# A change to a kernel

A Trainium2 kernel in Tile. Each change is traced through the code before it is run; then its result is given, and at the end why.

## The inputs

From the reference program:

~~~python
kernel_name = 'mk_prb_d1_jaxref_r4_5f4b47'
~~~

The reference program's inputs, by name, type and shape:

~~~text
L0_attn_x: float32 [4, 512, 512]
L0_attn_W_in: float32 [512, 512]
L0_attn_W_out: float32 [512, 512]
L0_attn_decay: float32 [512]
L0_attn_bias: float32 [512]
L0_ffn_wg_router: float32 [32, 512]
L0_ffn_w_gate: float32 [32, 512, 352]
L0_ffn_w_up: float32 [32, 512, 352]
L0_ffn_w_down: float32 [32, 352, 512]
L0_ffn_ws_gate: float32 [512, 704]
L0_ffn_ws_up: float32 [512, 704]
L0_ffn_ws_down: float32 [704, 512]
~~~

## The kernel

This version passes the check below.

~~~python
from contextlib import ExitStack
import concourse.bass as bass
import concourse.tile as tile
from concourse import mybir
from concourse._compat import with_exitstack
from concourse.bass import ds
from concourse.masks import make_identity
F32 = mybir.dt.float32
F32R = mybir.dt.float32r
F16 = mybir.dt.float16
I32 = mybir.dt.int32
U32 = mybir.dt.uint32
AF = mybir.ActivationFunctionType
ALU = mybir.AluOpType
AX = mybir.AxisListType
PSUM = bass.MemoryType.PSUM
DRAM = bass.MemoryType.DRAM
P = 128
T = 2048
D = 512
KD = 4
E = 32
F = 352
FS = 704
TOPK = 6
CAP = 768
NB = 4
TB = 512
NT = 16
NPAIR = NT * TOPK
FAST = [
    364, 366, 368, 370, 372, 374, 376, 378, 380, 382, 384, 384, 384, 384, 392, 392,
    396, 398, 400, 402, 406, 408, 412, 412, 418, 422, 426, 432, 438, 444, 454, 480,
]
OFF = [sum(FAST[:r]) for r in range(E)]
NROW = sum(FAST)
ABLK = 4
SLOW = 256
CAP2 = CAP - SLOW
SBLK = CAP2 // P
assert min(FAST) >= SLOW and max(FAST) <= ABLK * P and FAST == sorted(FAST)
MAIN = 384
FCH = [(0, 128), (128, 128), (256, 96)]
WA, WT, WD = KD * 512, KD * 192, 3 * D
@with_exitstack
def moe_attn_kernel(ctx, tc, x, wmoe, watt, wrt, decay, bias, ranks, out):
    nc = tc.nc
    dram = ctx.enter_context(tc.tile_pool(name="dram", bufs=1, space=DRAM))
    xn_d = dram.tile([T, D], F32, name="xn_d")
    xth_d = dram.tile([NB, P, KD * TB], F32, name="xth_d")
    xtl_d = dram.tile([NB, P, KD * TB], F32, name="xtl_d")
    base_d = dram.tile([T, D], F32, name="base_d")
    y_d = dram.tile([NROW, D], F32, name="y_d")
    y2_d = dram.tile([E * CAP2, D], F32, name="y2_d")
    const = ctx.enter_context(tc.tile_pool(name="const", bufs=1))
    psum = ctx.enter_context(tc.tile_pool(name="psum", bufs=1, space=PSUM))
    def bank(name, tag, bufs):
        return psum.tile([P, 512], F32, name=name, tag=tag, bufs=bufs)
    def const_iota(name, shape, pattern, mult, dt=F32):
        t = const.tile(shape, dt, name=name)
        nc.gpsimd.iota(
            t, pattern, base=0, channel_multiplier=mult,
            allow_small_or_imprecise_dtypes=True,
        )
        return t
    ident = const.tile([P, P], F32, name="ident")
    make_identity(nc, ident)
    iota_b = const_iota("iota_b", [P, P], [[1, P]], 0, F16)
    iota_e = const_iota("iota_e", [P, E], [[1, E]], 0)
    tokid = const_iota("tokid", [P, NT], [[P, NT]], 1)
    idx_tab = const.tile([P, E * ABLK], I32, name="idx_tab")
    order_i = const.tile([1, E], I32, name="order_i")
    over_i = const.tile([1, 1], I32, name="over_i")
    e6 = const.tile([P, NT, TOPK], F32, name="e6")
    pos6 = const.tile([P, NT, TOPK], F32, name="pos6")
    yrow = const.tile([P, NPAIR], I32, name="yrow")
    wk = const.tile([P, NPAIR], F32, name="wk")
    yrow2 = const.tile([P, NPAIR], I32, name="yrow2")
    wk2 = const.tile([P, NPAIR], F32, name="wk2")
    def split(hi, lo, src, hi_eng=None):
        (hi_eng or nc.scalar.copy)(hi, src)
        nc.vector.tensor_tensor(lo, src, hi.bitcast(F32), ALU.subtract)
    def mm3(ps, terms):
        seq = []
        for lh, ll, rh, rl in terms:
            seq += [(lh, rh), (lh, rl), (ll, rh)]
        for i, (l, r) in enumerate(seq):
            nc.tensor.matmul(ps, l, r, start=i == 0, stop=i == len(seq) - 1)
    sm = ctx.enter_context(tc.tile_pool(name="sm", bufs=1))
    ep = ctx.enter_context(tc.tile_pool(name="ep", bufs=1))
    def t8(name, tag, dt=F32R):
        n = WA * (2 if dt == F16 else 1)
        return ep.tile([P, n], dt, name=name, tag=tag, bufs=2)
    def t6(name, tag, dt=F32R, bufs=2):
        n = WD * (2 if dt == F16 else 1)
        return ep.tile([P, n], dt, name=name, tag=tag, bufs=bufs)
    def t2(name, tag, dt=F32, bufs=2):
        return ep.tile([P, 512], dt, name=name, tag=tag, bufs=bufs)
    def four(name, tag6, tag2, bufs2):
        a, b = t6(f"{name}a", tag6), t2(f"{name}b", tag2, F32R, bufs2)
        return [a[:, 0:512], a[:, 512:1024], a[:, 1024:1536], b], (a, b)
    wr_raw = t6("wr_raw", "dr", F32, 1)[:, 0 : KD * E].rearrange("p (k e) -> p k e", e=E)
    nc.sync.dma_start(wr_raw, wrt)
    wr2 = sm.tile([P, KD, 2 * E], F32R, name="wr2")
    split(wr2[:, :, 0:E], wr2[:, :, E : 2 * E], wr_raw)
    xth, xtl, xs = [], [], []
    for j in range(4):
        xj = t2(f"x{j}", "xe", bufs=6)
        nc.sync.dma_start(xj, x[ds(j * P, P), :])
        xs.append(xj)
    for i in range(4):
        xg = t6(f"xg{i}", ("dh", "dl")[i % 2], F32).rearrange("p (t d) -> p t d", t=3)
        j = 4 + 3 * i
        nc.sync.dma_start(xg, x[ds(j * P, 3 * P), :].rearrange("(t p) d -> p t d", p=P))
        xs += [xg[:, t] for t in range(3)]
    wh, wl = [], []
    for i in range(2):
        ra, rb = t6(f"wra{i}", "dr", F32, 1), t2(f"wrb{i}", "seg")
        nc.sync.dma_start(ra, watt[i][:, 0:1536])
        nc.sync.dma_start(rb, watt[i][:, 1536:2048])
        tags = ("hh", "s") if i == 0 else ("hl", "h")
        h, ht = four(f"wah{i}", *tags, 2)
        l, lt = four(f"wal{i}", *tags, 2)
        for hi, lo, src in zip(ht, lt, (ra, rb)):
            nc.scalar.copy(hi, src)
            nc.gpsimd.tensor_tensor(lo, src, hi.bitcast(F32), ALU.subtract)
        wh.append(h)
        wl.append(l)
    logits = sm.tile([P, NT, E], F32, name="logits")
    m8 = sm.tile([P, NT, 8], F32, name="m8")
    i8 = sm.tile([P, NT, 8], U32, name="i8")
    for b in range(NB):
        mv = sm.tile([P, 4, 2], F32, name=f"mv{b}", tag="mv", bufs=2)
        for t in range(4):
            j = 4 * b + t
            st = sm.tile([P, 6], F32, name=f"st{j}", tag="st", bufs=4)
            nc.vector.bn_stats(st, xs[j])
            nc.vector.bn_aggr(mv[:, t, :], st)
        ln = sm.tile([P, 6, 4], F32, name=f"ln{b}", tag="ln", bufs=2)
        ve, sd, r0, rr, rs, nb = (ln[:, i] for i in range(6))
        nc.vector.tensor_scalar(ve, mv[:, :, 1], 1e-5, None, ALU.add)
        nc.scalar.activation(sd, ve, AF.Sqrt)
        nc.vector.reciprocal(r0, sd)
        nc.vector.tensor_tensor(rr, r0, r0, ALU.mult)
        nc.vector.tensor_tensor(rr, rr, ve, ALU.mult)
        nc.vector.tensor_scalar(rr, rr, -0.5, 1.5, ALU.mult, ALU.add)
        nc.vector.tensor_tensor(rs, r0, rr, ALU.mult)
        nc.vector.scalar_tensor_tensor(nb, mv[:, :, 0], -1.0, rs, ALU.mult, ALU.mult)
        tags = ("xh", "xl") if b < 2 else ("gh", "gl")
        xh = t8(f"xh{b}", tags[0]).rearrange("p (k t) -> p k t", k=KD)
        xl = t8(f"xl{b}", tags[1]).rearrange("p (k t) -> p k t", k=KD)
        xth.append(xh)
        xtl.append(xl)
        lg = bank(f"lg{b}", "y", 2)
        for t in range(4):
            j = 4 * b + t
            xn = t2(f"xn{j}", ("ysb", "acc")[t % 2], bufs=3)
            nc.scalar.activation(
                xn, xs[j], AF.Identity, bias=nb[:, t : t + 1], scale=rs[:, t : t + 1]
            )
            nc.sync.dma_start(xn_d[ds(j * P, P), :], xn)
            ps = bank(f"pt{j}", *(("xt", 2), ("gu", 4))[t % 2])
            for k in range(KD):
                nc.tensor.transpose(
                    ps[:, k * P : (k + 1) * P], xn[:, k * P : (k + 1) * P], ident
                )
            psv = ps.rearrange("p (k t) -> p k t", k=KD)
            tt = slice(t * P, (t + 1) * P)
            split(xh[:, :, tt], xl[:, :, tt], psv)
            for k in range(KD):
                nc.tensor.matmul(
                    lg[:, t * 64 : t * 64 + 64], xh[:, k, tt], wr2[:, k, :],
                    start=k == 0, stop=False,
                )
                nc.tensor.matmul(
                    lg[:, t * 64 : t * 64 + E], xl[:, k, tt], wr2[:, k, 0:E],
                    start=False, stop=k == KD - 1,
                )
        nc.vector.tensor_reduce(
            logits[:, 4 * b : 4 * b + 4, :],
            lg[:, 0:256].rearrange("p (t h e) -> p t e h", t=4, h=2),
            AX.X,
            ALU.add,
        )
    iota_r = t8("iota_r", "gr", F16)[:, 0 : P * 24].rearrange("p (b c) -> p b c", c=24)
    nc.gpsimd.iota(
        iota_r, [[1, P], [0, 24]], base=0, channel_multiplier=0,
        allow_small_or_imprecise_dtypes=True,
    )
    tri_i = sm.tile([P, P], F32, name="tri_i")
    nc.gpsimd.iota(
        tri_i, [[1, P]], base=0, channel_multiplier=-1,
        allow_small_or_imprecise_dtypes=True,
    )
    tri = sm.tile([P, P], F16, name="tri")
    nc.vector.tensor_scalar(tri, tri_i, 0.0, None, ALU.is_gt)
    ones = sm.tile([P, P], F16, name="ones")
    nc.vector.memset(ones, 1.0)
    pcol = sm.tile([P, 1], I32, name="pcol")
    nc.gpsimd.iota(pcol, [[0, 1]], base=0, channel_multiplier=1)
    pei = sm.tile([P, 2], I32, name="pei")
    nc.vector.tensor_single_scalar(pei[:, 0:1], pcol, E - 1, ALU.bitwise_and)
    nc.vector.tensor_single_scalar(pei[:, 1:2], pcol, 5, ALU.logical_shift_right)
    pef = sm.tile([P, 2], F32, name="pef")
    nc.vector.tensor_copy(pef, pei)
    peh = sm.tile([P, 1], F16, name="peh")
    nc.vector.tensor_copy(peh, pei[:, 0:1])
    kc_r = sm.tile([E, 1], F32, name="kc_r")
    nc.sync.dma_start(kc_r, ranks)
    def t_sel(name):
        t = ep.tile([P, WT], F32, name=name, tag="tr", bufs=1)
        return t.rearrange("p (j k e) -> p j k e", k=TOPK, e=E)
    oh = t8("oh", "gr", F16)[:, 0 : NPAIR * E].rearrange(
        "p (j k e) -> p j k e", k=TOPK, e=E
    )
    mask = sm.tile([P, NT, E], F16, name="mask")
    tot = sm.tile([P, E], F16, name="tot")
    nc.vector.memset(tot, 0.0)
    tab_ps = bank("tab_ps", "gu", 4)
    for b in range(NB):
        bs_ = slice(4 * b, 4 * b + 4)
        for j in range(4 * b, 4 * b + 4):
            nc.vector.max(m8[:, j, :], logits[:, j, :])
            nc.vector.max_index(i8[:, j, :], m8[:, j, :], logits[:, j, :])
        nc.vector.tensor_copy(e6[:, bs_], i8[:, bs_, 0:TOPK])
        nc.vector.tensor_tensor(
            oh[:, bs_].rearrange("p j k e -> p (j k) e"),
            e6[:, bs_].rearrange("p j k -> p (j k)").unsqueeze(2).to_broadcast([P, 24, E]),
            iota_e.unsqueeze(1).to_broadcast([P, 24, E]),
            ALU.is_equal,
        )
        with nc.allow_low_precision("small integers"):
            nc.vector.tensor_reduce(
                mask[:, bs_], oh[:, bs_].rearrange("p j k e -> p j e k"), AX.X, ALU.add
            )
        pos_ps = bank(f"pos{b}", "y", 2)
        seq = [(slice(0, 4), ones, tot)]
        for t in range(4):
            seq.append((slice(t, t + 1), tri, mask[:, 4 * b + t]))
            if t < 3:
                seq.append((slice(t + 1, 4), ones, mask[:, 4 * b + t]))
        for i, (o, l, r) in enumerate(seq):
            n = o.stop - o.start
            nc.tensor.matmul(
                pos_ps[:, o.start * E : o.stop * E].rearrange("p (j e) -> p j e", e=E),
                l, r.unsqueeze(1).to_broadcast([P, n, E]),
                start=i == 0, stop=i == len(seq) - 1, skip_group_check=True,
            )
        with nc.allow_low_precision("small integers"):
            tb = sm.tile([P, E], F16, name=f"tb{b}", tag="tb", bufs=2)
            nc.vector.tensor_reduce(
                tb, mask[:, bs_].rearrange("p j e -> p e j"), AX.X, ALU.add
            )
            nc.vector.tensor_tensor(tot, tot, tb, ALU.add)
        sel = t_sel(f"sel{b}")
        nc.vector.tensor_tensor(
            sel, oh[:, bs_],
            pos_ps[:, 0 : 4 * E].rearrange("p (j e) -> p j e", e=E)
            .unsqueeze(2).to_broadcast([P, 4, TOPK, E]),
            ALU.mult,
        )
        nc.vector.tensor_reduce(
            pos6[:, bs_].rearrange("p j k -> p (j k)"),
            sel.rearrange("p j k e -> p (j k) e"), AX.X, ALU.add,
        )
        ci = sm.tile([P, 3, 24], I32, name=f"ci{b}", tag="ci", bufs=2)
        nc.vector.tensor_copy(ci[:, 0], pos6[:, bs_].rearrange("p j k -> p (j k)"))
        nc.vector.tensor_single_scalar(ci[:, 1], ci[:, 0], 7, ALU.logical_shift_right)
        nc.vector.tensor_single_scalar(ci[:, 2], ci[:, 0], P - 1, ALU.bitwise_and)
        cf = sm.tile([P, 24], F32, name=f"cf{b}", tag="cf", bufs=2)
        nc.vector.tensor_copy(cf, ci[:, 1])
        cab = sm.tile([P, 2, 24], F16, name=f"cab{b}", tag="cab", bufs=2)
        nc.vector.scalar_tensor_tensor(
            cab[:, 0], cf, float(E), e6[:, bs_].rearrange("p j k -> p (j k)"),
            ALU.mult, ALU.add,
        )
        nc.vector.tensor_copy(cab[:, 1], ci[:, 2])
        ohs, ohb = [], t6(f"ohb{b}", "dr", F16, 1).rearrange("p (c b) -> p c b", c=24)
        for i in range(2):
            o = t6(f"oh{i}_{b}", "g3", F16)[:, 0 : P * 24]
            o = o.rearrange("p (b c) -> p b c", c=24)
            nc.vector.tensor_tensor(
                o, iota_r, cab[:, i].unsqueeze(1).to_broadcast([P, P, 24]), ALU.is_equal
            )
            ohs.append(o)
        for t in range(4):
            j = 4 * b + t
            cs = slice(t * TOPK, (t + 1) * TOPK)
            nc.scalar.mul(
                ohb[:, cs], ohs[1].rearrange("p b c -> p c b")[:, cs], tokid[:, j : j + 1]
            )
            for k in range(TOPK):
                nc.tensor.matmul(
                    tab_ps[:, 0:P], ohs[0][:, :, t * TOPK + k], ohb[:, t * TOPK + k],
                    start=j == 0 and k == 0, stop=j == NT - 1 and k == TOPK - 1,
                )
    tabt = sm.tile([P, P], F16, name="tabt")
    nc.vector.tensor_copy(tabt, tab_ps[:, 0:P])
    tot4 = sm.tile([P, ABLK, E], F16, name="tot4")
    nc.vector.tensor_copy(tot4, tot.unsqueeze(1).to_broadcast([P, ABLK, E]))
    cnt_ps = bank("cnt_ps", "xt", 2)
    nc.tensor.matmul(
        cnt_ps[:, 0:2], tot4.rearrange("p a e -> p (a e)"), ones[:, 0:2],
        start=True, stop=False, skip_group_check=True,
    )
    nc.tensor.matmul(
        cnt_ps[:, E : 2 * E], ones, tot, start=False, stop=True, skip_group_check=True
    )
    key_c = sm.tile([P, 1], F32, name="key_c")
    nc.vector.scalar_tensor_tensor(
        key_c, pef[:, 0:1], 1.0 / 64, cnt_ps[:, 0:1], ALU.mult, ALU.add
    )
    key_f = sm.tile([P, E], F32, name="key_f")
    nc.vector.scalar_tensor_tensor(
        key_f, iota_e, 1.0 / 64, cnt_ps[:, E : 2 * E], ALU.mult, ALU.add
    )
    less = sm.tile([P, E], F32, name="less")
    nc.vector.tensor_scalar(less, key_f, key_c, None, ALU.is_lt)
    rank_c = sm.tile([P, 1], F32, name="rank_c")
    nc.vector.tensor_reduce(rank_c, less, AX.X, ALU.add)
    more = sm.tile([P, E], F16, name="more")
    nc.vector.tensor_scalar(more, key_f, key_c, None, ALU.is_gt)
    pc = sm.tile([P, 1], F32, name="pc")
    nc.vector.scalar_tensor_tensor(
        pc, rank_c, float(ABLK), pef[:, 1:2], ALU.mult, ALU.add
    )
    perm = sm.tile([P, P], F16, name="perm")
    nc.vector.tensor_scalar(perm, iota_b, pc, None, ALU.is_equal)
    rt_ps = bank("rt_ps", "xt", 2)
    nc.tensor.matmul(
        rt_ps[:, 0:P], tabt, perm, start=True, stop=False, skip_group_check=True
    )
    nc.tensor.matmul(
        rt_ps[0:E, P : P + E], peh[0:E].to_broadcast([E, E]), perm[0:E, 0:P:ABLK],
        start=False, stop=False, skip_group_check=True,
    )
    nc.tensor.matmul(
        rt_ps[:, P + E : P + 2 * E], ones[0:E], more[0:E],
        start=False, stop=True, skip_group_check=True,
    )
    nc.vector.tensor_copy(order_i, rt_ps[0:1, P : P + E])
    nc.vector.tensor_copy(idx_tab, rt_ps[:, 0:P])
    r_of = sm.tile([E, E], F32, name="r_of")
    nc.vector.tensor_scalar(
        r_of, rt_ps[0:E, P + E : P + 2 * E], pef[0:E, 0:1], None, ALU.is_equal
    )
    kc_ps = bank("kc_ps", "xt", 2)
    nc.tensor.matmul(
        kc_ps[:, 0:E], kc_r.to_broadcast([E, P]), r_of, start=True, stop=True
    )
    kc = sm.tile([P, E], F32, name="kc")
    nc.vector.tensor_copy(kc, kc_ps[:, 0:E])
    oc_i = sm.tile([1, 2, E], I32, name="oc_i")
    nc.vector.tensor_copy(oc_i[:, 0], kc[0:1])
    nc.vector.tensor_single_scalar(oc_i[:, 1], oc_i[:, 0], 511, ALU.bitwise_and)
    oc_f = sm.tile([1, E], F32, name="oc_f")
    nc.vector.tensor_copy(oc_f, oc_i[:, 1])
    over = sm.tile([1, E], F32, name="over")
    nc.vector.tensor_tensor(over, cnt_ps[0:1, E : 2 * E], oc_f, ALU.is_gt)
    over1 = sm.tile([1, 1], F32, name="over1")
    nc.vector.tensor_reduce(over1, over, AX.X, ALU.max)
    nc.vector.tensor_copy(over_i, over1)
    kc6 = sm.tile([P, NPAIR], F32, name="kc6")
    for b in range(NB):
        bs_ = slice(4 * b, 4 * b + 4)
        sel = t_sel(f"selk{b}")
        nc.gpsimd.tensor_tensor(
            sel.rearrange("p j k e -> p (j k) e"),
            oh[:, bs_].rearrange("p j k e -> p (j k) e"),
            kc.unsqueeze(1).to_broadcast([P, 24, E]),
            ALU.mult,
        )
        nc.vector.tensor_reduce(
            kc6[:, 24 * b : 24 * b + 24],
            sel.rearrange("p j k e -> p (j k) e"), AX.X, ALU.add,
        )
    oc6 = ep.tile([P, 512], I32, name="oc6", tag="seg", bufs=2)[:, 0 : 3 * NPAIR].rearrange("p (i c) -> p i c", i=3)
    nc.vector.tensor_copy(oc6[:, 0], kc6)
    nc.vector.tensor_single_scalar(oc6[:, 1], oc6[:, 0], 9, ALU.logical_shift_right)
    nc.vector.tensor_single_scalar(oc6[:, 2], oc6[:, 0], 511, ALU.bitwise_and)
    of6 = t2("of6", "seg")[:, 0 : 2 * NPAIR].rearrange("p (i c) -> p i c", i=2)
    nc.vector.tensor_copy(of6, oc6[:, 1:3])
    pos, exp6 = (t.rearrange("p j k -> p (j k)") for t in (pos6, e6))
    in1 = sm.tile([P, NPAIR], F32, name="in1")
    nc.vector.tensor_tensor(in1, pos, of6[:, 1], ALU.is_lt)
    in2 = sm.tile([P, NPAIR], F32, name="in2")
    nc.vector.scalar_tensor_tensor(in2, pos, float(CAP), in1, ALU.is_lt, ALU.subtract)
    stp = sm.tile([P, NPAIR], F32, name="stp")
    nc.vector.tensor_tensor(stp, pos, in1, ALU.mult)
    nc.vector.tensor_tensor(yrow, of6[:, 0], stp, ALU.add)
    nc.vector.scalar_tensor_tensor(stp, pos, float(SLOW), in2, ALU.subtract, ALU.mult)
    nc.vector.scalar_tensor_tensor(yrow2, exp6, float(CAP2), stp, ALU.mult, ALU.add)
    sh_l = t2("sh_l", "seg").rearrange("p (j e) -> p j e", e=E)
    nc.vector.tensor_tensor(
        sh_l, logits, m8[:, :, 0:1].to_broadcast([P, NT, E]), ALU.subtract
    )
    ex = sh_l
    nc.scalar.activation(ex, sh_l, AF.Exp)
    zs = sm.tile([P, NT], F32, name="zs")
    nc.vector.tensor_reduce(zs, ex, AX.X, ALU.add)
    nc.vector.reciprocal(zs, zs)
    s6 = sm.tile([P, NT, TOPK], F32, name="s6")
    nc.vector.tensor_tensor(
        s6, m8[:, :, 0:TOPK], m8[:, :, 0:1].to_broadcast([P, NT, TOPK]), ALU.subtract
    )
    nc.scalar.activation(s6, s6, AF.Exp)
    nc.vector.tensor_tensor(
        s6, s6, zs.unsqueeze(2).to_broadcast([P, NT, TOPK]), ALU.mult
    )
    ws = sm.tile([P, NT], F32, name="ws")
    nc.vector.tensor_reduce(ws, s6, AX.X, ALU.add)
    nc.vector.tensor_scalar(ws, ws, 1e-20, None, ALU.add)
    nc.vector.reciprocal(ws, ws)
    nc.vector.tensor_tensor(
        s6, s6, ws.unsqueeze(2).to_broadcast([P, NT, TOPK]), ALU.mult
    )
    for w, i in ((wk, in1), (wk2, in2)):
        nc.vector.tensor_tensor(w, s6.rearrange("p j k -> p (j k)"), i, ALU.mult)
    dec = sm.tile([P, KD], F32, name="dec")
    nc.sync.dma_start(dec, decay)
    dsg = sm.tile([P, KD], F32, name="dsg")
    nc.scalar.activation(dsg, dec, AF.Sigmoid)
    dsg1 = sm.tile([P, KD], F32, name="dsg1")
    nc.vector.tensor_scalar(dsg1, dsg, -1.0, 1.0, ALU.mult, ALU.add)
    bias_b = sm.tile([P, D], F32, name="bias_b")
    nc.sync.dma_start(bias_b, bias.to_broadcast([P, D]))
    for b in range(NB):
        sth, _ = four(f"sth{b}", "dh", "ysb", 3)
        stl, _ = four(f"stl{b}", "dl", "xe", 6)
        for ec in range(KD):
            es = slice(ec * P, (ec + 1) * P)
            ps = bank(f"pin{b}{ec}", "gu", 4)
            mm3(ps, [
                (wh[0][k][:, es], wl[0][k][:, es], xth[b][:, k, :], xtl[b][:, k, :])
                for k in range(KD)
            ])
            st = t2(f"seg{b}{ec}", "seg", bufs=2)
            nc.scalar.mul(st, ps, dsg1[:, ec : ec + 1])
            nc.vector.tensor_tensor_scan(
                st, dsg[:, ec : ec + 1].to_broadcast([P, TB]), st, 0.0, ALU.mult, ALU.add
            )
            nc.scalar.copy(sth[ec], st)
            nc.gpsimd.tensor_tensor(stl[ec], st, sth[ec].bitcast(F32), ALU.subtract)
        for h, d in ((xth, xth_d), (xtl, xtl_d)):
            nc.sync.dma_start(d[b], h[b].rearrange("p k t -> p (k t)").bitcast(F32))
        for t in range(4):
            j = 4 * b + t
            ts_ = slice(t * P, (t + 1) * P)
            xb = t2(f"xb{j}", "acc", bufs=3)
            nc.sync.dma_start(xb, x[ds(j * P, P), :])
            nc.gpsimd.tensor_tensor(xb, xb, bias_b, ALU.add)
            ps = bank(f"po{j}", "y", 2)
            mm3(ps, [(sth[k][:, ts_], stl[k][:, ts_], wh[1][k], wl[1][k]) for k in range(KD)])
            nc.vector.tensor_tensor(xb, ps, xb, ALU.add)
            nc.sync.dma_start(base_d[ds(j * P, P), :], xb)
    def load_raw(r):
        if r < E:
            reg = nc.sync.value_load(order_i[0:1, r : r + 1], min_val=0, max_val=E - 1)
            src = wmoe[ds(reg, 1), :, :].rearrange("o p f -> (o p) f")
        else:
            src = wmoe[r]
        ar = t8(f"ar{r}", "gr", F32)
        tr = ep.tile([P, WT], F32, name=f"tr{r}", tag="tr", bufs=1)
        dr = t6(f"dr{r}", "dr", F32, 1)
        nc.sync.dma_start(ar, src[:, 0:WA])
        nc.sync.dma_start(tr, src[:, WA : WA + WT])
        nc.sync.dma_start(dr, src[:, WA + WT :])
        return ar, tr, dr
    def split_main(r, ar, dr):
        gh, gl = t8(f"gh{r}", "gh"), t8(f"gl{r}", "gl")
        for i in range(2):
            s = slice(i * WA // 2, (i + 1) * WA // 2)
            split(gh[:, s], gl[:, s], ar[:, s])
        dh, dl = t6(f"dh{r}", "dh"), t6(f"dl{r}", "dl")
        for i in range(2):
            s = slice(i * WD // 2, (i + 1) * WD // 2)
            split(dh[:, s], dl[:, s], dr[:, s])
        return gh, gl, dh, dl
    def load_expert(r):
        ar, tr, dr = load_raw(r)
        gh, gl, dh, dl = split_main(r, ar, dr)
        g3 = t6(f"g3_{r}", "g3")
        v = g3.rearrange("p (k c m) -> p k c m", k=KD, c=3)
        tv = tr.rearrange("p (k w m) -> p k w m", k=KD, w=2)
        nc.scalar.copy(v[:, :, 0:3:2, 0:96], tv)
        nc.vector.tensor_tensor(
            v[:, :, 1, 0:96], tv[:, :, 0], v[:, :, 0, 0:96].bitcast(F32), ALU.subtract
        )
        nc.vector.tensor_tensor(
            v[:, :, :, 96:128],
            tv[:, :, 1].rearrange("p k (c m) -> p k c m", c=3),
            v[:, :, 2, 0:96].bitcast(F32).rearrange("p k (c m) -> p k c m", c=3),
            ALU.subtract,
        )
        return (
            gh.rearrange("p (k f) -> p k f", k=KD), gl.rearrange("p (k f) -> p k f", k=KD),
            v, dh.rearrange("p (c d) -> p c d", c=3), dl.rearrange("p (c d) -> p c d", c=3),
        )
    def blocks(r):
        n = FAST[r]
        return [(a * P, min(P, n - a * P)) for a in range((n + P - 1) // P)]
    def gather(r):
        xe = []
        for a, (s0, m) in enumerate(blocks(r)):
            xg = t2(f"xe{r}_{a}", "xe", bufs=6)
            c = r * ABLK + a
            nc.gpsimd.indirect_dma_start(
                out=xg[:m], out_offset=None, in_=xn_d[:, :],
                in_offset=bass.IndirectOffsetOnAxis(ap=idx_tab[:m, c : c + 1], axis=0),
                bounds_check=T - 1, oob_is_err=False,
            )
            xe.append(xg)
        return xe
    def turn(r, xe):
        n = FAST[r]
        xh = t8(f"exh{r}", "xh").rearrange("p (k t) -> p k t", k=KD)
        xl = t8(f"exl{r}", "xl").rearrange("p (k t) -> p k t", k=KD)
        for k in range(KD):
            ps = bank(f"ext{r}_{k}", "xt", 2)
            for (s0, m), xg in zip(blocks(r), xe):
                nc.tensor.transpose(
                    ps[:, s0 : s0 + m], xg[:m, k * P : (k + 1) * P], ident[:m, :m]
                )
            split(xh[:, k, :n], xl[:, k, :n], ps[:, :n])
        return xh, xl
    htail = [const.tile([P, 3, P], F32R, name=f"htail{i}") for i in range(2)]
    for h in htail:
        nc.vector.memset(h.bitcast(F32), 0.0)
    def has_tail(n):
        return MAIN < n <= MAIN + 64
    def expert_up(r, w, xt):
        n = FAST[r]
        gh, gl, g3, _, _ = w
        xh, xl = xt
        hh = t6(f"hh{r}", "hh").rearrange("p (c t) -> p c t", c=3)
        hl = t6(f"hl{r}", "hl").rearrange("p (c t) -> p c t", c=3)
        ht = htail[r % 2]
        nm = MAIN if has_tail(n) else n
        for c, (f0, fm) in enumerate(FCH):
            s = t2(f"s{r}_{c}", "s")[:fm, :n]
            h = t2(f"h{r}_{c}", "h")
            if c < 2:
                ps = []
                for i in range(2):
                    p_ = bank(f"eg{r}_{c}_{i}", "gu", 4)
                    fs = slice(i * 256 + f0, i * 256 + f0 + P)
                    mm3(p_[:, :n], [
                        (gh[:, k, fs], gl[:, k, fs], xh[:, k, :n], xl[:, k, :n])
                        for k in range(KD)
                    ])
                    ps.append(p_[:, :n])
                nc.scalar.activation(s, ps[0], AF.Silu)
                h = h[:, :n]
                nc.vector.tensor_tensor(h, s, ps[1], ALU.mult)
            else:
                ps = []
                for i in range(3):
                    p_ = bank(f"eg{r}_{c}_{i}", "gu", 4)[:, :n]
                    for k in range(KD):
                        nc.tensor.matmul(
                            p_, g3[:, k, i], xh[:, k, :n],
                            start=k == 0, stop=i == 1 and k == KD - 1,
                        )
                        if i != 1:
                            nc.tensor.matmul(
                                p_, g3[:, k, i], xl[:, k, :n], start=False, stop=k == KD - 1
                            )
                    ps.append(p_)
                nc.scalar.copy(h[0:32, :n], ps[0][96:128])
                nc.scalar.copy(s, ps[1][0:96])
                nc.vector.tensor_tensor(s, s, ps[0][0:96], ALU.add)
                nc.scalar.copy(h[32:64, :n], ps[1][96:128])
                nc.scalar.activation(s, s, AF.Silu)
                nc.scalar.copy(h[64:96, :n], ps[2][96:128])
                h = h[0:96, :n]
                nc.vector.tensor_tensor(h, h, ps[2][0:96], ALU.add)
                nc.vector.tensor_tensor(h, h, s, ALU.mult)
            split(hh[:fm, c, :nm], hl[:fm, c, :nm], h[:, :nm])
            if nm < n:
                split(ht[:fm, c, : n - nm], ht[:fm, c, 64 : 64 + n - nm], h[:, nm:n])
        return hh, hl, ht
    def expert_down(r, w, hs):
        n = FAST[r]
        dh, dl = w[3:]
        hh, hl, ht = hs
        for a, (s0, m) in enumerate(blocks(r)):
            ps = bank(f"ey{r}_{a}", "y", 2)
            ysb = t2(f"ysb{r}_{a}", "ysb", bufs=3)
            if s0 == MAIN and has_tail(n):
                i = 0
                for c, (f0, fm) in enumerate(FCH):
                    for d in (dh, dl):
                        nc.tensor.matmul(
                            ps, ht[:fm, c], d[:fm, c], start=i == 0, stop=i == 5
                        )
                        i += 1
                nc.scalar.copy(ysb[:m], ps[64 : 64 + m])
                nc.vector.tensor_tensor(ysb[:m], ysb[:m], ps[:m], ALU.add)
            else:
                sl = slice(s0, s0 + m)
                mm3(ps[:m], [
                    (hh[:fm, c, sl], hl[:fm, c, sl], dh[:fm, c], dl[:fm, c])
                    for c, (f0, fm) in enumerate(FCH)
                ])
                nc.scalar.copy(ysb[:m], ps[:m])
            nc.scalar.dma_start(y_d[ds(OFF[r] + s0, m), :], ysb[:m])
    ws, xes, xts = {}, {}, {}
    for r in range(2):
        xes[r] = gather(r)
        ws[r] = load_expert(r)
        if r == 0:
            xts[r] = turn(r, xes[r])
    for r in range(E):
        hs = expert_up(r, ws[r], xts[r])
        if r + 1 < E:
            xts[r + 1] = turn(r + 1, xes[r + 1])
        if r + 2 < E:
            xes[r + 2] = gather(r + 2)
            ws[r + 2] = load_expert(r + 2)
        expert_down(r, ws[r], hs)
    gsh, gsl = t6("gsh", "g3"), t6("gsl", "g3")
    sw = []
    for i in range(2):
        ar, tr, dr = load_raw(E + i)
        sw.append(split_main(E + i, ar, dr))
        s = slice(i * WT, (i + 1) * WT)
        split(gsh[:, s], gsl[:, s], tr)
    def ws_gu(i, k, f):
        q = (11 * k + f) * P
        if q < 2 * WA:
            return sw[q // WA][i][:, q % WA : q % WA + P]
        return (gsh, gsl)[i][:, q - 2 * WA : q - 2 * WA + P]
    def ws_d(i, c):
        return sw[c // 3][2 + i][:, c % 3 * D : (c % 3 + 1) * D]
    for b in range(NB):
        xh, xl = (
            t8(f"s{n}{b}", n).rearrange("p (k t) -> p k t", k=KD) for n in ("xh", "xl")
        )
        nc.sync.dma_start(xh.rearrange("p k t -> p (k t)").bitcast(F32), xth_d[b])
        nc.sync.dma_start(xl.rearrange("p k t -> p (k t)").bitcast(F32), xtl_d[b])
        hhs, hls = (
            [t6(f"s{n}{b}_{i}", n).rearrange("p (c t) -> p c t", c=3) for i in range(2)]
            for n in ("hh", "hl")
        )
        def shared_mm(name, f):
            ps = bank(name, "gu", 4)
            mm3(ps, [(ws_gu(0, k, f), ws_gu(1, k, f), xh[:, k], xl[:, k]) for k in range(KD)])
            return ps
        for c in range(5):
            pg = shared_mm(f"sg{b}_{c}", c)
            pu = shared_mm(f"su{b}_{c}", 5 + c)
            s, h = t2(f"ss{b}_{c}", "s"), t2(f"sh{b}_{c}", "h")
            nc.scalar.activation(s, pg, AF.Silu)
            nc.vector.tensor_tensor(h, s, pu, ALU.mult)
            split(hhs[c // 3][:, c % 3], hls[c // 3][:, c % 3], h)
        ps = shared_mm(f"sgu{b}", 10)
        H = slice(64, 128)
        s, h = t2(f"ss{b}_5", "s"), t2(f"sh{b}_5", "h")
        nc.scalar.activation(s[H], ps[0:64], AF.Silu)
        nc.vector.tensor_tensor(h[H], s[H], ps[H], ALU.mult)
        hst, hsl = hhs[1][:, 2], hls[1][:, 2]
        nc.scalar.copy(hst[0:64], h[H])
        nc.scalar.copy(hsl[H], h[H])
        nc.vector.tensor_tensor(hst[H], h[H], hsl[H].bitcast(F32), ALU.subtract)
        for t in range(4):
            j = 4 * b + t
            sl = slice(t * P, (t + 1) * P)
            acc = t2(f"acc{j}", "acc", bufs=3)
            nc.sync.dma_start(acc, base_d[ds(j * P, P), :])
            for k in range(TOPK):
                c = j * TOPK + k
                yg = t2(f"yg{c}", "xe", bufs=6)
                nc.gpsimd.indirect_dma_start(
                    out=yg, out_offset=None, in_=y_d[:, :],
                    in_offset=bass.IndirectOffsetOnAxis(ap=yrow[:, c : c + 1], axis=0),
                    bounds_check=NROW - 1, oob_is_err=False,
                )
                nc.vector.scalar_tensor_tensor(
                    acc, yg, wk[:, c : c + 1], acc, ALU.mult, ALU.add
                )
            ps = bank(f"sy{j}", "y", 2)
            seq = []
            for c in range(5):
                hh_, hl_ = hhs[c // 3][:, c % 3, sl], hls[c // 3][:, c % 3, sl]
                seq += [(hh_, ws_d(0, c)), (hh_, ws_d(1, c)), (hl_, ws_d(0, c))]
            seq += [(hst[:, sl], ws_d(0, 5)), (hst[0:64, sl], ws_d(1, 5)[0:64])]
            for i, (l, rr_) in enumerate(seq):
                nc.tensor.matmul(ps, l, rr_, start=i == 0, stop=i == len(seq) - 1)
            osb = t2(f"osb{j}", "ysb", bufs=3)
            nc.vector.tensor_tensor(osb, ps, acc, ALU.add)
            nc.scalar.dma_start(out[ds(j * P, P), :], osb)
    with tc.tile_pool(name="gp", bufs=1) as gp:
        flag = nc.values_load(over_i[0:1, 0:1], min_val=0, max_val=1)
        with tc.If(flag > 0):
            pi = ep.tile([P, 512], I32, name="pi", tag="seg", bufs=2)[:, 0 : 3 * NPAIR].rearrange("p (i c) -> p i c", i=3)
            nc.vector.tensor_copy(pi[:, 0], pos6.rearrange("p j k -> p (j k)"))
            nc.vector.tensor_single_scalar(pi[:, 1], pi[:, 0], 7, ALU.logical_shift_right)
            nc.vector.tensor_single_scalar(pi[:, 2], pi[:, 0], P - 1, ALU.bitwise_and)
            pf = t2("pf", "seg")[:, 0 : 2 * NPAIR].rearrange("p (i c) -> p i c", i=2)
            nc.vector.tensor_copy(pf, pi[:, 1:3])
            nc.vector.tensor_scalar(
                pf[:, 0], pf[:, 0], float(SLOW // P), float(E), ALU.subtract, ALU.mult
            )
            nc.vector.tensor_tensor(
                pf[:, 0], pf[:, 0], e6.rearrange("p j k -> p (j k)"), ALU.add
            )
            tab2_ps = bank("tab2_ps", "y", 2)
            for c in range(NPAIR):
                j = c // TOPK
                oa = gp.tile([P, SBLK * E], F16, name=f"goa{c}", tag="goa")
                nc.vector.tensor_scalar(
                    oa, iota_b[:, 0 : SBLK * E], pf[:, 0, c : c + 1], tokid[:, j : j + 1],
                    ALU.is_equal, ALU.mult,
                )
                ob = gp.tile([P, P], F16, name=f"gob{c}", tag="gob")
                nc.vector.tensor_scalar(
                    ob, iota_b, pf[:, 1, c : c + 1], None, ALU.is_equal
                )
                nc.tensor.matmul(
                    tab2_ps[:, 0 : SBLK * E], ob, oa, start=c == 0, stop=c == NPAIR - 1
                )
            tab2 = gp.tile([P, SBLK * E], I32, name="tab2")
            nc.vector.tensor_copy(tab2, tab2_ps[:, 0 : SBLK * E])
            with tc.For_i(0, E) as r:
                src = wmoe[ds(r, 1), :, :].rearrange("o p f -> (o p) f")
                gw = ep.tile([P, WA], F32, name="gw", tag="gr", bufs=2)
                nc.sync.dma_start(gw, src[:, 0:WA])
                tw = ep.tile([P, WT], F32, name="tw", tag="tr", bufs=1)
                nc.sync.dma_start(tw, src[:, WA : WA + WT])
                gw = gw.rearrange("p (k f) -> p k f", k=KD)
                tw = tw.rearrange("p (k f) -> p k f", k=KD)
                dw = ep.tile([P, WD], F32, name="dw", tag="dr", bufs=1)
                nc.sync.dma_start(dw, src[:, WA + WT :])
                dw = dw.rearrange("p (c d) -> p c d", c=3)
                for a in range(SBLK):
                    ix = gp.tile([P, 1], I32, name=f"ix{a}", tag="ix")
                    nc.vector.tensor_copy(ix, tab2[:, ds(r + a * E, 1)])
                    xg = t2(f"gx{a}", "xe", bufs=6)
                    nc.gpsimd.indirect_dma_start(
                        out=xg, out_offset=None, in_=xn_d[:, :],
                        in_offset=bass.IndirectOffsetOnAxis(ap=ix[:, 0:1], axis=0),
                        bounds_check=T - 1, oob_is_err=False,
                    )
                    ps = bank(f"gxt{a}", "xt", 2)
                    for k in range(KD):
                        ks = slice(k * P, (k + 1) * P)
                        nc.tensor.transpose(ps[:, ks], xg[:, ks], ident)
                    xt = t2(f"gxs{a}", "acc", bufs=3).rearrange("p (k t) -> p k t", k=KD)
                    nc.vector.tensor_copy(xt.rearrange("p k t -> p (k t)"), ps)
                    h = t2(f"gh{a}", "h").rearrange("p (c t) -> p c t", t=P)
                    for c, (f0, fm) in enumerate(FCH):
                        pgu = []
                        for w in range(2):
                            pw = bank(f"gg{a}_{c}_{w}", "gu", 4)
                            for k in range(KD):
                                nc.tensor.matmul(
                                    pw[:fm, :P],
                                    gw[:, k, w * 256 + f0 : w * 256 + f0 + fm]
                                    if c < 2
                                    else tw[:, k, w * 96 : w * 96 + 96],
                                    xt[:, k, :],
                                    start=k == 0, stop=k == KD - 1,
                                )
                            pgu.append(pw)
                        s = t2(f"gs{a}_{c}", "xe", bufs=6)[:, :P]
                        nc.scalar.activation(s[:fm], pgu[0][:fm, :P], AF.Silu)
                        nc.vector.tensor_tensor(
                            h[:fm, c, :], s[:fm], pgu[1][:fm, :P], ALU.mult
                        )
                    py = bank(f"gy{a}", "y", 2)
                    for c, (f0, fm) in enumerate(FCH):
                        nc.tensor.matmul(
                            py, h[:fm, c, :], dw[:fm, c, :], start=c == 0, stop=c == 2
                        )
                    ysb = t2(f"gysb{a}", "xe", bufs=6)
                    nc.scalar.copy(ysb, py)
                    nc.sync.dma_start(
                        y2_d[ds(r * CAP2 + a * P, P), :], ysb
                    )
            for j in range(NT):
                acc = t2(f"gacc{j}", "acc", bufs=3)
                nc.sync.dma_start(acc, out[ds(j * P, P), :])
                for k in range(TOPK):
                    c = j * TOPK + k
                    yg = t2(f"gyg{c}", "xe", bufs=6)
                    nc.gpsimd.indirect_dma_start(
                        out=yg, out_offset=None, in_=y2_d[:, :],
                        in_offset=bass.IndirectOffsetOnAxis(ap=yrow2[:, c : c + 1], axis=0),
                        bounds_check=E * CAP2 - 1, oob_is_err=False,
                    )
                    nc.vector.scalar_tensor_tensor(
                        acc, yg, wk2[:, c : c + 1], acc, ALU.mult, ALU.add
                    )
                nc.sync.dma_start(out[ds(j * P, P), :], acc)
def kernel(**inputs):
    import numpy as np
    import concourse.bacc as bacc
    from concourse.bass_utils import run_bass_kernel_spmd
    g = {k: np.asarray(v) for k, v in inputs.items()}
    def rows(a, n):
        return a.reshape(*a.shape[:-2], n, P, a.shape[-1]).swapaxes(-3, -2)
    wmoe = np.zeros((E + 2, P, WA + WT + WD), np.float32)
    wg, wu, wd = g["L0_ffn_w_gate"], g["L0_ffn_w_up"], g["L0_ffn_w_down"]
    for c0, f in ((0, slice(0, 256)), (WA, slice(256, F))):
        w = rows(np.concatenate([wg[:, :, f], wu[:, :, f]], -1), KD).reshape(E, P, -1)
        wmoe[:E, :, c0 : c0 + w.shape[-1]] = w
    dn = np.zeros((E, P, 3, D), np.float32)
    for c, (f0, fm) in enumerate(FCH):
        dn[:, :fm, c] = wd[:, f0 : f0 + fm]
    wmoe[:E, :, WA + WT :] = dn.reshape(E, P, WD)
    sg, su, sd = g["L0_ffn_ws_gate"], g["L0_ffn_ws_up"], g["L0_ffn_ws_down"]
    sgu = rows(np.concatenate([sg[:, :640], su[:, :640], sg[:, 640:], su[:, 640:]], -1), KD)
    sgu = sgu.reshape(P, 2 * (WA + WT))
    for i in range(2):
        wmoe[E + i, :, :WA] = sgu[:, i * WA : (i + 1) * WA]
        wmoe[E + i, :, WA : WA + WT] = sgu[:, 2 * WA + i * WT : 2 * WA + (i + 1) * WT]
    sdn = wmoe[E:, :, WA + WT :].reshape(2, P, 3, D)
    sdn[0] = rows(sd[:384], 3)
    sdn[1, :, :2] = rows(sd[384:640], 2)
    sdn[1, :64, 2] = sd[640:]
    sdn[1, 64:, 2] = sd[640:]
    wmoe[E:, :, WA + WT :] = sdn.reshape(2, P, WD)
    arrays = {
        "x": np.ascontiguousarray(g["L0_attn_x"].reshape(T, D)),
        "wmoe": wmoe,
        "watt": np.ascontiguousarray(
            np.stack([rows(g["L0_attn_W_in"].T, KD), rows(g["L0_attn_W_out"].T, KD)]).reshape(2, P, KD * D)
        ),
        "wrt": np.ascontiguousarray(rows(g["L0_ffn_wg_router"].T, KD)),
        "decay": np.ascontiguousarray(g["L0_attn_decay"].reshape(KD, P).T),
        "bias": np.ascontiguousarray(g["L0_attn_bias"].reshape(1, D)),
        "ranks": np.array([[512 * o + n] for o, n in zip(OFF, FAST)], np.float32),
    }
    nc = bacc.Bacc("TRN2", target_bir_lowering=False, num_devices=1)
    args = [
        nc.dram_tensor(n, a.shape, mybir.dt.from_np(a.dtype), kind="ExternalInput").ap()
        for n, a in arrays.items()
    ]
    out = nc.dram_tensor("out", (T, D), F32, kind="ExternalOutput").ap()
    with tile.TileContext(nc) as tc:
        moe_attn_kernel(tc, *args, out)
    r = run_bass_kernel_spmd(nc, [arrays], core_ids=[0])
    return r.results[0]["out"].reshape(4, 512, 512)
~~~

## The check

Each version is built for the chip and then run in the instruction-level simulator with its race detector on. The run must end, and the outputs must be finite and agree with the reference within bounds. A version can fail by a data race, a semaphore race, a deadlock, NaN or inf, wrong values, a read of memory that it has not written, or a refusal by the build. The simulator fills memory that was never written with NaN and refuses most reads of bytes that still belong to an earlier tile. Tile gives a tile its slot at its first write; tiles of one tag take their slots in the order in which the code first writes them, while other ready work may be reordered; a deadlock over slots is found when the kernel is built.

## Change 1, to the kernel above

~~~diff
--- before.py
+++ after.py
@@ -159,7 +159,7 @@
                 xn, xs[j], AF.Identity, bias=nb[:, t : t + 1], scale=rs[:, t : t + 1]
             )
             nc.sync.dma_start(xn_d[ds(j * P, P), :], xn)
-            ps = bank(f"pt{j}", *(("xt", 2), ("gu", 4))[t % 2])
+            ps = bank(f"pt{j}", "xt", 2)
             for k in range(KD):
                 nc.tensor.transpose(
                     ps[:, k * P : (k + 1) * P], xn[:, k * P : (k + 1) * P], ident
@@ -207,16 +207,17 @@
     nc.vector.tensor_copy(peh, pei[:, 0:1])
     kc_r = sm.tile([E, 1], F32, name="kc_r")
     nc.sync.dma_start(kc_r, ranks)
+    def t_tr(name, dt=F32):
+        return ep.tile([P, WT], dt, name=name, tag="tr", bufs=1)
     def t_sel(name):
-        t = ep.tile([P, WT], F32, name=name, tag="tr", bufs=1)
-        return t.rearrange("p (j k e) -> p j k e", k=TOPK, e=E)
+        return t_tr(name).rearrange("p (j k e) -> p j k e", k=TOPK, e=E)
     oh = t8("oh", "gr", F16)[:, 0 : NPAIR * E].rearrange(
         "p (j k e) -> p j k e", k=TOPK, e=E
     )
     mask = sm.tile([P, NT, E], F16, name="mask")
     tot = sm.tile([P, E], F16, name="tot")
     nc.vector.memset(tot, 0.0)
-    tab_ps = bank("tab_ps", "gu", 4)
+    tab_ps = bank("tab_ps", "y", 2)
     for b in range(NB):
         bs_ = slice(4 * b, 4 * b + 4)
         for j in range(4 * b, 4 * b + 4):
@@ -374,11 +375,11 @@
             kc6[:, 24 * b : 24 * b + 24],
             sel.rearrange("p j k e -> p (j k) e"), AX.X, ALU.add,
         )
-    oc6 = ep.tile([P, 512], I32, name="oc6", tag="seg", bufs=2)[:, 0 : 3 * NPAIR].rearrange("p (i c) -> p i c", i=3)
+    oc6 = t_tr("oc6", I32)[:, 0 : 3 * NPAIR].rearrange("p (i c) -> p i c", i=3)
     nc.vector.tensor_copy(oc6[:, 0], kc6)
     nc.vector.tensor_single_scalar(oc6[:, 1], oc6[:, 0], 9, ALU.logical_shift_right)
     nc.vector.tensor_single_scalar(oc6[:, 2], oc6[:, 0], 511, ALU.bitwise_and)
-    of6 = t2("of6", "seg")[:, 0 : 2 * NPAIR].rearrange("p (i c) -> p i c", i=2)
+    of6 = t_tr("of6")[:, 0 : 2 * NPAIR].rearrange("p (i c) -> p i c", i=2)
     nc.vector.tensor_copy(of6, oc6[:, 1:3])
     pos, exp6 = (t.rearrange("p j k -> p (j k)") for t in (pos6, e6))
     in1 = sm.tile([P, NPAIR], F32, name="in1")
@@ -390,7 +391,7 @@
     nc.vector.tensor_tensor(yrow, of6[:, 0], stp, ALU.add)
     nc.vector.scalar_tensor_tensor(stp, pos, float(SLOW), in2, ALU.subtract, ALU.mult)
     nc.vector.scalar_tensor_tensor(yrow2, exp6, float(CAP2), stp, ALU.mult, ALU.add)
-    sh_l = t2("sh_l", "seg").rearrange("p (j e) -> p j e", e=E)
+    sh_l = t_tr("sh_l")[:, 0 : NT * E].rearrange("p (j e) -> p j e", e=E)
     nc.vector.tensor_tensor(
         sh_l, logits, m8[:, :, 0:1].to_broadcast([P, NT, E]), ALU.subtract
     )
@@ -425,7 +426,7 @@
     bias_b = sm.tile([P, D], F32, name="bias_b")
     nc.sync.dma_start(bias_b, bias.to_broadcast([P, D]))
     for b in range(NB):
-        sth, _ = four(f"sth{b}", "dh", "ysb", 3)
+        sth, _ = four(f"sth{b}", "dh", "xe", 6)
         stl, _ = four(f"stl{b}", "dl", "xe", 6)
         for ec in range(KD):
             es = slice(ec * P, (ec + 1) * P)
@@ -449,7 +450,7 @@
             xb = t2(f"xb{j}", "acc", bufs=3)
             nc.sync.dma_start(xb, x[ds(j * P, P), :])
             nc.gpsimd.tensor_tensor(xb, xb, bias_b, ALU.add)
-            ps = bank(f"po{j}", "y", 2)
+            ps = bank(f"po{j}", "gu", 4)
             mm3(ps, [(sth[k][:, ts_], stl[k][:, ts_], wh[1][k], wl[1][k]) for k in range(KD)])
             nc.vector.tensor_tensor(xb, ps, xb, ALU.add)
             nc.sync.dma_start(base_d[ds(j * P, P), :], xb)
~~~

### Trace

1. The diff, hunk by hunk.
 - `ps = bank(f"pt{j}", "xt", 2)`: all 16 x-transpose banks move to tag `xt`; odd ones leave `gu`.
 - `t_tr(name, dt)`: new helper, `[P, WT]` in `ep`, tag `tr`, bufs=1. `t_sel` now calls it with the same shape, dtype and tag.
 - `tab_ps`: from `gu` (4 banks) to `y` (2 banks).
 - `oc6`, `of6`, `sh_l`: from `seg` (bufs 2, 512 columns) to `tr` (bufs 1, WT = 768 columns), sliced to 288, 192 and 512 columns.
 - `sth` part b: from `ysb` (3) to `xe` (6), the tag that `stl` part b already uses.
 - `po{j}`: from `y` (2) to `gu` (4).

2. `pt{j}` on two banks. For j=0 the four transposes write slot A, and `split(xh[:, :, tt], xl[:, :, tt], psv)` reads it on ScalarE and then VectorE. j=1 takes slot B; j=2 needs A, which is free once both reads of `pt0` have finished. Neither read needs a later `xt` tile. At j=15 the same holds. The next `xt` tiles are `cnt_ps`, `rt_ps` and `kc_ps`. `over` still reads `cnt_ps[0:1, E : 2 * E]` after `kc_ps` is written. With `cnt_ps` and `rt_ps` in the two slots, `kc_ps` needs one of them: `rt_ps` is last read by `r_of`, which comes before the `kc_ps` matmul, so that slot comes free. This part is less parallel and still proceeds.

3. `tab_ps` in `y`. The bank is opened at j=0, k=0 and closed at j=15, k=5, so it is held through all four b trips. First writes in `y` run `pos0`, `tab_ps`, `pos1`, `pos2`, `pos3`, because `pos0`'s matmuls come before the first `tab_ps` matmul. Does `pos1` find a bank? `pos0` is last read by the `sel` multiply of trip 0, so its bank returns to the free pool while `tab_ps` keeps the other. `pos2` and `pos3` take that same bank in turn. Before this, `lg2` and `lg3` must be reduced into `logits`, which depends on no `y` tile of the loop. Two live tiles do not share a bank, so `tab_ps`'s first `start=True` cannot clear bits in a `pos` bank. The suspicion closes.

4. `t_sel` through `t_tr`: same pool, tag, shape and dtype. WT = 4 × 192 = 768 = 4 × 6 × 32, so the four-way view fits. `sel0` is read by its `tensor_reduce` into `pos6` before `sel1` is written; the `selk` tiles likewise drain into `kc6`. Nothing reads two of them at once, so one slot serves.

5. `oc6` in `tr`. The first write is `nc.vector.tensor_copy(oc6[:, 0], kc6)`. It needs `selk3` to be released, and `selk3`'s only reader is the reduce that fills `kc6[:, 72:96]`, which is earlier and waits on nothing in `tr`. `oc6` then holds the only slot. The two `tensor_single_scalar` lines read `oc6[:, 0]` and write `oc6[:, 1]` and `oc6[:, 2]` inside the same tile, which is harmless.

6. `of6` in `tr`. The question is whether its first write can obtain the slot. That first write is `nc.vector.tensor_copy(of6, oc6[:, 1:3])`. The destination `of6` is a fresh tile under tag `tr`, and with `bufs=1` the single slot belongs to `oc6`. `oc6` is released only after its last accessor has finished, and that last accessor is this same copy, which reads `oc6[:, 1:3]`. So the copy cannot be placed until `oc6` is released, and `oc6` is not released until the copy has run. Could another tile free a slot? `t_tr` gives `bufs=1` and every other user of the tag does too, so there is no second slot. Could the release come earlier? Only if the copy did not read `oc6`; its source is a view of exactly that tile. Could reordering help? The copy would have to precede itself. The previous code put both under `seg` with two slots, and there `of6` took the second. The cycle does not depend on data or timing.

7. `sh_l` in `tr`: its first write is the subtract from `logits` and `m8`, neither of them in `tr`. The reads of `of6` are `in1` and `yrow`, both earlier. Were `of6` placed, `sh_l` would follow it without trouble. 512 of 768 columns is in range.

8. `sth` part b in `xe`. Per b trip two `xe` tiles are live, `sthb` and `stlb`; both are first written at ec=3, and after them the `po` matmuls read them. Two trips take four of six slots, and the earlier `x0`..`x3` tiles are finished by then. Shape `[P, 512]` and dtype F32R equal what `stl` uses. No cycle here.

9. `po{j}` in `gu`: per trip four `pin` banks and then four `po` banks rotate over four slots. Each `pin` bank is drained by `nc.scalar.mul(st, ps, dsg1...)`, each `po` bank by the add into `xb`. Neither drain waits on a later bank. PSUM totals stay at 2 + 2 + 4 = 8 banks, which matches the eight 2 KiB banks the Trainium skill's PSUM page gives.

10. Space: no tag gains a larger tile. `tr` tiles keep 768 × 4 = 3072 bytes in one slot, and the other tags keep their sizes and counts.

11. Weighing: the bank moves, `sth` and `sh_l` all close. The `oc6` to `of6` copy needs its source and its destination live together in a one-slot tag. That is certain on every schedule, and it is met when slots are assigned at build time, before any value is computed. The forecast is a deadlock over the `tr` slot.

Verdict before the run: it deadlocks (chance of passing: 2 in 100).

### Result

The version deadlocked.

~~~text
DeadlockException: Deadlock detected!
Tile of6_891 (needed by I-892, InstTensorCopy from kernel.py::383) is waiting for a slot of tag 'tr' of pool 'ep' (bufs=1); all of that tag's slots are held by oc6_887.
Tile acc3_9050 (needed by I-9051, InstDMACopy from kernel.py::670) is waiting for a slot of tag 'acc' of pool 'ep' (bufs=3); all of that tag's slots are held by acc0_8891, acc1_8944, acc2_8997.
Tile exh2_1953 (needed by I-1959, InstTensorCopy from kernel.py::81) is waiting for a slot of tag 'xh' of pool 'ep' (bufs=2); all of that tag's slots are held by exh0_1574, exh1_1744.
Tile ext2_2_1967 (needed by I-1968, InstMatmult from kernel.py::522) is waiting for a slot of tag 'xt' of pool 'psum' (bufs=2); all of that tag's slots are held by ext2_0_1955, ext2_1_1961.
Tile xe4_0_2188 (needed by I-2191, InstDMACopy from kernel.py::508) is waiting for a slot of tag 'xe' of pool 'ep' (bufs=6); all of that tag's slots are held by xe2_0_1770, xe2_1_1774, xe2_2_1778, xe3_0_1979, xe3_1_1983, xe3_2_1987.
If the tiles on a line above must be live at the same time, raise bufs= for their tag or give some of them another tag.
  line 841, in kernel: with tile.TileContext(nc) as tc:
~~~

## Trying a fix

Step 6 found this fault: `of6_891`, needed by I-892 at line 383, waits for the `tr` slot (bufs=1) that `oc6_887`, the source of that copy, holds. The other four waits follow downstream. The two tiles need separate slots; `seg` has two.

~~~diff
--- before.py
+++ after.py
@@ -380,5 +380,5 @@
     nc.vector.tensor_single_scalar(oc6[:, 1], oc6[:, 0], 9, ALU.logical_shift_right)
     nc.vector.tensor_single_scalar(oc6[:, 2], oc6[:, 0], 511, ALU.bitwise_and)
-    of6 = t_tr("of6")[:, 0 : 2 * NPAIR].rearrange("p (i c) -> p i c", i=2)
+    of6 = t2("of6", "seg")[:, 0 : 2 * NPAIR].rearrange("p (i c) -> p i c", i=2)
     nc.vector.tensor_copy(of6, oc6[:, 1:3])
     pos, exp6 = (t.rearrange("p j k -> p (j k)") for t in (pos6, e6))
~~~

With `of6` in `seg`, the copy has its destination while `oc6` keeps `tr`. The copy then releases `oc6`, so `sh_l` can follow. In `seg`, `wrb0` and `wrb1` are drained by their splits, and the scan tiles come later. No tag grows, and the 192 columns fit in 512. The remaining risk is a second fault hidden among the bank moves or `sth` in `xe`; their releases all depend on earlier work, so passing is likely. Chance of passing: 93 in 100.

The patched version passed the check.

The run confirms that a second slot for `of6` removes the deadlock and that nothing hidden behind it fails the check; the patched version was not run on a chip. The patch cures the fault. It gives up only the move of `of6` to `tr`; `oc6` and `sh_l` stay there. The bank moves and `sth` in `xe` passed together, so no hunk is proven alone.

## Why change 1 failed

The deciding rule, from the check's text and the message, is that a tile takes its slot at its first write and holds it until its last access. A copy between two tiles of one tag therefore needs two slots. In the earlier kernel both tiles stood under `seg` with `bufs=2`, which gave the destination the second slot.

On a chip. The build stops while the instructions are being ordered, so no program exists and nothing reaches a chip.

The trace in hindsight. Step 6 decided it and holds. The clearing of `tab_ps`, `sth` and `po` in steps 3, 8 and 9 is borne out in the simulator: the patched version keeps those lines and passes.

To carry over. When tiles move to a tag, check that no more of them than its `bufs` must be live at once: a deadlock follows where the first write of a tile must come no later than an access that the release of every slot of the tag waits for. The plainest case is one instruction that reads one tile and makes the first write of another in a tag with `bufs=1`.
